# A change to a kernel

A Trainium2 kernel in raw Bass. Each change is traced through the code before it is run; then its result is given, and at the end why.

## The inputs

From the reference program:

~~~python
kernel_name = 'mk_adj_resnorm_d4_adj_r2_9f6244'
~~~

The reference program's inputs, by name, type and shape:

~~~text
x: float32 [64, 128, 128]
adj: float32 [128, 128]
L0_gnn_W1: float32 [128, 128]
L0_gnn_b1: float32 [128]
L0_gnn_W2: float32 [128, 128]
L0_gnn_b2: float32 [128]
L1_gnn_Wg0: float32 [128, 128]
L1_gnn_bg0: float32 [128]
L1_gnn_Wg1: float32 [128, 128]
L1_gnn_bg1: float32 [128]
L1_gnn_Wih: float32 [4, 512, 128]
L1_gnn_Whh: float32 [4, 512, 128]
L1_gnn_bih: float32 [4, 512]
L1_gnn_bhh: float32 [4, 512]
L2_gnn_W: float32 [128, 128]
L2_gnn_a: float32 [256, 1]
L3_gnn_W: float32 [128, 384]
~~~

## The kernel

This version passes the check below. Parts that the changes do not touch are left out, as marked.

~~~python
import concourse.bass as bass
from concourse import mybir
ALU = mybir.AluOpType
ACT = mybir.ActivationFunctionType
F32 = mybir.dt.float32
AX_X = mybir.AxisListType.X
N = 128
REFLECTIONS = N - 1
SHIFTS = 16
ROUNDS = 3
LOW, HIGH = -0.1251, 2.1253
SEEN = 3.0e-6
class Tally:
    def __init__(self, engine, semaphore):
        self.engine, self.semaphore, self.value = engine, semaphore, 0
    def done(self, instruction):
        instruction.then_inc(self.semaphore, 1)
        self.value = self.value + 1
        return self.value
    def until(self, value):
        self.engine.wait_ge(self.semaphore, value)
    def wait(self):
        self.engine.wait_ge(self.semaphore, self.value)
    def step(self, instruction):
        self.done(instruction)
        self.wait()
def spectral_basis(nc, sb, psum, sem, adj_dram, A, QT):
    tail_ident = sb("tail_ident", [N, 1 + N])
    tail = tail_ident[:, 0:1]
    ident = tail_ident[:, 1:1 + N]
    below = sb("below", [N, N])
    ones = sb("ones", [N, N])
    M = sb("M", [N, N + 1])
    E = sb("E", [N, N])
    D = sb("D", [N, N])
    small = sb("small", [N, 32])
    w_row = sb("w_row", [N, N + 1])
    z_scaled = sb("z_scaled", [N, N])
    p2 = sb("p2", [N, 2])
    next_row = sb("next_row", [N, N + 1])
    p_row = sb("p_row", [N, N])
    w_col = sb("w_col", [N, 1])
    tiny = sb("tiny", [N, 1])
    base = sb("base", [N, 2])
    pair = sb("pair", [N, 2])
    scrap = sb("scrap", [N, N])
    scrap2 = sb("scrap2", [N, N])
    tailP = psum("tailP", [N, 512])
    nextP = psum("nextP", [N, 512])
    productP = psum("productP", [N, 512])
    product_colP = psum("product_colP", [N, 512])
    zP = psum("zP", [N, 512])
# ... lines 53 to 55 left out
    dve = sem("dve_step")
# ... lines 57 to 61 left out
    lap_ready = sem("lap_ready")
    lapT_ready = sem("lapT_ready")
    table_ready = sem("table_ready")
    tail_ready = sem("tail_ready")
    matrix_ready = sem("matrix_ready")
    scaled_ready = sem("scaled_ready")
    z_scaled_ready = sem("z_scaled_ready")
    q_ready = sem("q_ready")
    beta_ready = sem("beta_ready")
    beta_next_ready = sem("beta_next_ready")
    gain_ready = sem("gain_ready")
    p_col_ready = sem("p_col_ready")
    scaled_p_ready = sem("scaled_p_ready")
    w_row_used = sem("w_row_used")
    norm_ready = sem("norm_ready")
    tail_row_ready = sem("tail_row_ready")
    next_row_ready = sem("next_row_ready")
    next_row_copied = sem("next_row_copied")
    product_ready = sem("product_ready")
    product_col_ready = sem("product_col_ready")
    w_ready = sem("w_ready")
    z_ready = sem("z_ready")
    diag_ready = sem("diag_ready")
    diag_row_ready = sem("diag_row_ready")
    def col(j, n=1):
        return small[:, j:j + n]
    (NORM, POSITIVE, NBETA, BETA, NHALF_WW, NGAIN, DEGREE, C2, NGW, PC, NGP, NUC, DEG, DI, SOME, EXPONENT, DIAG, ROWSUM,
     TABLE, WY, BETA_P, BETA_NEXT) = range(22)
    with nc.Block() as block:
        @block.sync
        def _(sp):
            sp.dma_start(A[:], adj_dram).then_inc(adj_in, 16)
        @block.gpsimd
        def _(pool):
            t = Tally(pool, pool_step)
            t.done(nc.gpsimd.memset(ident, 0.0))
            t.done(nc.gpsimd.memset(below[:], 1.0))
            t.done(nc.gpsimd.memset(ones[:], 1.0))
            t.done(nc.gpsimd.memset(tiny[:], 1e-30))
            t.done(nc.gpsimd.memset(E[:], 0.0))
            t.done(nc.gpsimd.memset(w_row[:, N:N + 1], 0.0))
            t.done(nc.gpsimd.memset(M[:, N:N + 1], 0.0))
            t.done(nc.gpsimd.memset(next_row[:, N:N + 1], 0.0))
            t.wait()
            t.done(nc.gpsimd.affine_select(out=ident, in_=ident, compare_op=ALU.not_equal, fill=1.0,
                                           base=0, pattern=[[-1, N]], channel_multiplier=1))
            t.done(nc.gpsimd.affine_select(out=below[:], in_=below[:], compare_op=ALU.is_gt, fill=0.0,
                                           base=0, pattern=[[-1, N]], channel_multiplier=1))
            t.wait()
            nc.gpsimd.memset(col(EXPONENT), -0.5).then_inc(masks_ready, 1)
            pool.wait_ge(deg_base, 1)
            nc.gpsimd.tensor_tensor(col(DI), col(DEG), col(EXPONENT), ALU.pow).then_inc(deg_root, 1)
            with pool.Fori(0, REFLECTIONS) as k:
                pool.wait_ge(z_scaled_ready, k + 1)
                nc.gpsimd.tensor_tensor(QT[:], QT[:], z_scaled[:], ALU.add).then_inc(q_ready, 1)
        @block.tensor
        def _(pe):
            pe.wait_ge(masks_ready, 1)
            pe.wait_ge(adj_in, 16)
            pe.matmul(zP[:, 0:1], A[:], ones[:, 0:1], start=True, stop=True).then_inc(colsum_ready, 1)
            pe.wait_ge(di_diag_ready, 1)
            pe.matmul(tailP[:, 0:N], ones[:], scrap[:], start=True, stop=True).then_inc(di_row_ready, 1)
            pe.wait_ge(lap_ready, 1)
            pe.transpose(nextP[:, 0:N], scrap2[:], ident).then_inc(lapT_ready, 1)
            with pe.Fori(0, REFLECTIONS) as k:
                now = pe.snap(k + 1)
                pe.wait_ge(tail_ready, now)
                tails = tail.to_broadcast([N, N])
                pe.matmul(tailP[:, 0:1 + N], tails, tail_ident[:], start=True, stop=True).then_inc(tail_row_ready, 1)
                pe.matmul(nextP[:, 0:N], pair[:, 1:2].to_broadcast([N, N]), ident, start=True,
                          stop=True).then_inc(next_row_ready, 1)
                pe.wait_ge(matrix_ready, now)
                pe.matmul(productP[:, 0:N], tails, M[:, 0:N], start=True, stop=True).then_inc(product_ready, 1)
                pe.matmul(product_colP[:, 0:1], M[:, 0:N], tail, start=True, stop=True).then_inc(product_col_ready, 1)
                pe.wait_ge(w_ready, now)
                pe.wait_ge(q_ready, now)
                pe.matmul(zP[:, 0:N], w_col[:, 0:1].to_broadcast([N, N]), QT[:], start=True,
                          stop=True).then_inc(z_ready, 1)
            pe.wait_ge(diag_ready, 1)
            pe.matmul(tailP[:, 0:N], ones[:], scrap[:], start=True, stop=True).then_inc(diag_row_ready, 1)
        @block.scalar
        def _(act):
            act.wait_ge(masks_ready, 1)
            nc.scalar.activation(col(TABLE), tiny[:], ACT.Sqrt).then_inc(table_ready, 1)
            act.wait_ge(table_ready, 1)
            with act.Fori(0, REFLECTIONS) as k:
                now = act.snap(k + 1)
                act.wait_ge(tail_row_ready, now)
                nc.scalar.activation(col(NORM), tailP[:, 0:1], ACT.Sqrt, bias=tiny[:])
                act.wait_ge(w_row_used, now)
                nc.scalar.activation(w_row[:, 0:N], tailP[:, 1:1 + N], ACT.Copy).then_inc(norm_ready, 1)
                act.wait_ge(next_row_ready, now)
                act.wait_ge(matrix_ready, now)
                nc.scalar.activation(next_row[:, 0:N], nextP[:, 0:N], ACT.Copy).then_inc(next_row_copied, 1)
                act.wait_ge(beta_ready, now)
                nc.scalar.activation(w_col[:], ident[:, bass.ds(now, 1)], ACT.Identity, scale=col(BETA),
                                     bias=tail).then_inc(w_ready, 1)
                nc.scalar.activation(col(BETA_NEXT), pair[:, 1:2], ACT.Copy, scale=col(BETA)).then_inc(beta_next_ready, 1)
                act.wait_ge(product_col_ready, now)
                act.wait_ge(beta_next_ready, now)
                nc.scalar.activation(col(PC), product_colP[:, 0:1], ACT.Identity, bias=col(BETA_NEXT)).then_inc(p_col_ready, 1)
                act.wait_ge(gain_ready, now)
                act.wait_ge(w_ready, now)
                nc.scalar.activation(col(NGW), w_col[:], ACT.Copy, scale=col(NGAIN)).then_inc(scaled_ready, 1)
                act.wait_ge(p_col_ready, now)
                nc.scalar.activation(col(NGP), col(PC), ACT.Copy, scale=col(NGAIN)).then_inc(scaled_p_ready, 1)
                act.wait_ge(z_ready, now)
                act.wait_ge(scaled_ready, now)
                nc.scalar.activation(z_scaled[:], zP[:, 0:N], ACT.Copy, scale=col(NGW)).then_inc(z_scaled_ready, 1)
        @block.vector
        def _(v):
            t = Tally(v, dve)
            V = nc.vector
            v.sem_inc(w_row_used, 1)
            v.wait_ge(masks_ready, 1)
            v.wait_ge(adj_in, 16)
            V.tensor_copy(QT[:], ident).then_inc(q_ready, 1)
            t.done(V.memset(productP[:, N:N + 1], 0.0))
            t.done(V.tensor_tensor_reduce(out=scrap[:], in0=A[:], in1=ident, scale=1.0, scalar=0.0,
# ... lines 181 to 183 left out
            t.step(V.scalar_tensor_tensor(col(DEGREE), col(ROWSUM), zP[:, 0:1], col(DIAG), ALU.add, ALU.subtract))
            V.tensor_scalar(col(DEG), col(DEGREE), 1.0e-30, None, ALU.max).then_inc(deg_base, 1)
            t.step(V.tensor_scalar(col(SOME), col(DEGREE), 0.0, None, ALU.is_gt))
            v.wait_ge(deg_root, 1)
            t.step(V.tensor_tensor(col(DI), col(DI), col(SOME), ALU.mult))
            V.tensor_scalar(scrap[:], ident, col(DI), None, ALU.mult).then_inc(di_diag_ready, 1)
            t.step(V.scalar_tensor_tensor(w_row[:, 0:N], ident, col(DEGREE), A[:], ALU.mult, ALU.subtract))
            v.wait_ge(di_row_ready, 1)
            V.scalar_tensor_tensor(scrap2[:], w_row[:, 0:N], col(DI), tailP[:, 0:N], ALU.mult, ALU.mult).then_inc(lap_ready, 1)
            v.wait_ge(lapT_ready, 1)
            t.step(V.tensor_tensor(scrap[:], scrap2[:], nextP[:, 0:N], ALU.add))
            V.tensor_scalar(M[:, 0:N], scrap[:], 0.5, None, ALU.mult).then_inc(matrix_ready, 1)
            v.wait_ge(matrix_ready, 1)
            t.done(V.tensor_copy(pair[:, 1:2], M[:, 1:2]))
            V.tensor_tensor(tail, M[:, 0:1], below[:, 0:1], ALU.mult).then_inc(tail_ready, 1)
            base_count, per = t.value, 12
            with v.Fori(0, REFLECTIONS) as k:
                t.value = base_count + k * per
                now = v.snap(k + 1)
                v.wait_ge(norm_ready, now)
                first = w_row[:, bass.ds(now, 1)]
                t.step(V.scalar_tensor_tensor(col(POSITIVE), first, 0.0, col(NORM), ALU.is_ge, ALU.mult))
                V.scalar_tensor_tensor(col(BETA), col(POSITIVE), 2.0, col(NORM), ALU.mult, ALU.subtract).then_inc(beta_ready, 1)
                t.step(V.scalar_tensor_tensor(col(NBETA), col(POSITIVE), -2.0, col(NORM), ALU.mult, ALU.add))
                half_ww = t.done(V.tensor_scalar(col(NHALF_WW), first, col(BETA), col(NBETA), ALU.add, ALU.mult))
                whole_row = t.done(V.tensor_tensor(first, first, col(BETA), ALU.add))
                t.until(half_ww)
                V.reciprocal(col(NGAIN), col(NHALF_WW)).then_inc(gain_ready, 1)
                v.wait_ge(next_row_copied, now)
                v.wait_ge(product_ready, now)
                p_near = t.done(V.scalar_tensor_tensor(p2[:], next_row[:, bass.ds(now, 2)], col(BETA),
                                                       productP[:, bass.ds(now, 2)], ALU.mult, ALU.add))
                t.until(whole_row)
                t.done(V.tensor_tensor_reduce(out=scrap[:], in0=productP[:, 0:N], in1=w_row[:, 0:N], scale=1.0, scalar=0.0,
                                              op0=ALU.mult, op1=ALU.add, accum_out=col(WY)))
                t.until(p_near)
                t.step(V.tensor_tensor(col(BETA_P), p2[:, 0:1], col(BETA), ALU.mult))
                v.wait_ge(gain_ready, now)
                c2 = t.done(V.tensor_scalar(col(C2), col(WY), col(BETA_P), col(NGAIN), ALU.add, ALU.mult))
                v.wait_ge(scaled_ready, now)
                t.done(V.scalar_tensor_tensor(base[:], p2[:], col(NGW), M[:, bass.ds(now, 2)], ALU.mult, ALU.add))
                v.wait_ge(scaled_p_ready, now)
                t.until(c2)
                t.step(V.scalar_tensor_tensor(col(NUC), col(NGW), col(C2), col(NGP), ALU.mult, ALU.add))
                t.step(V.scalar_tensor_tensor(pair[:], w_row[:, bass.ds(now, 2)], col(NUC), base[:], ALU.mult, ALU.add))
                V.tensor_tensor(tail, pair[:, 0:1], below[:, bass.ds(now, 1)], ALU.mult).then_inc(tail_ready, 1)
                V.scalar_tensor_tensor(M[:, 0:N], w_row[:, 0:N], col(NUC), M[:, 0:N], ALU.mult,
                                       ALU.add).then_inc(w_row_used, 1)
                t.step(V.scalar_tensor_tensor(p_row[:], next_row[:, 0:N], col(BETA), productP[:, 0:N], ALU.mult, ALU.add))
                v.wait_ge(w_row_used, v.snap(now + 1))
                V.scalar_tensor_tensor(M[:, 0:N], p_row[:], col(NGW), M[:, 0:N], ALU.mult, ALU.add).then_inc(matrix_ready, 1)
                V.tensor_copy(E[:, bass.ds(k, 1)], col(NBETA))
            t.value = base_count + REFLECTIONS * per
            v.wait_ge(matrix_ready, REFLECTIONS + 1)
            V.tensor_tensor(scrap[:], M[:, 0:N], ident, ALU.mult).then_inc(diag_ready, 1)
            v.wait_ge(diag_row_ready, 1)
            t.step(V.tensor_copy(D[:], tailP[:, 0:N]))
    return ident, ones, E, D
def reversed_columns(ap, n):
    (p_step, p), (step, _) = ap.ap
    return bass.AP(ap.tensor, ap.offset + (n - 1) * step, [[p_step, p], [-step, n]])
def spectral_vectors(nc, sb, psum, sem, ident, ones, E, D, QT, U, UT, constants):
# ... lines 246 to 262 left out
    small = sb("small2", [N, 16])
    a = sb("a", [N, N])
    Dd, Du, Rd, Ru = (sb(name, [N, N]) for name in ("pivot_down", "pivot_up", "inverse_pivot_down", "inverse_pivot_up"))
    gam = sb("gam", [N, N])
    hit = sb("hit", [N, N])
    upto = sb("upto", [N, N])
    F = sb("F", [N, N])
    G = sb("G", [N, N])
    Y = sb("Y", [N, N])
    Yb = sb("Yb", [N, N])
    YT = sb("YT", [N, N])
# ... lines 274 to 277 left out
    sumP = psum("sumP", [N, 512])
# ... lines 279 to 282 left out
    norm2_ready = sem("ynorm2_ready")
    norm_ready = sem("ynorm_ready")
# ... lines 285 to 288 left out
    (LO, H, C, RS, TOP, TOP2, NN, RT, RN, SCORE, SG, MID) = range(12)
    def col(j):
        return small[:, j:j + 1]
    load, turn, keep, mark = constants
    with nc.Block() as block:
        @block.sync
        def _(sp):
            load(sp)
        @block.gpsimd
        def _(pool):
            mark(pool)
            t = Tally(pool, pool_step)
            nc.gpsimd.iota(frac[:], [[1, SHIFTS]], base=1, channel_multiplier=0,
                           allow_small_or_imprecise_dtypes=True).then_inc(tables, 1)
            nc.gpsimd.iota(spread[:], [[1, SHIFTS]], base=1, channel_multiplier=SHIFTS,
                           allow_small_or_imprecise_dtypes=True).then_inc(tables, 1)
            nc.gpsimd.iota(order[:], [[1, N]], base=0, channel_multiplier=0,
                           allow_small_or_imprecise_dtypes=True).then_inc(tables, 1)
            nc.gpsimd.iota(rank[:], [[-1, N]], base=2 * N, channel_multiplier=0,
                           allow_small_or_imprecise_dtypes=True).then_inc(tables, 1)
            nc.gpsimd.iota(index[:], [[0, 1]], base=0, channel_multiplier=1,
                           allow_small_or_imprecise_dtypes=True).then_inc(tables, 1)
            nc.gpsimd.memset(weight[:, 0:1], 1.0e12).then_inc(tables, 1)
            nc.gpsimd.memset(weight[:, 1:2], 1.0e6).then_inc(tables, 1)
            nc.gpsimd.memset(weight[:, 2:3], 0.5).then_inc(tables, 1)
            nc.gpsimd.memset(Rd[:, N - 1:N], 0.0).then_inc(tables, 1)
            nc.gpsimd.memset(G[:], 0.0).then_inc(tables, 1)
        @block.tensor
        def _(pe):
            turn(pe)
            pe.wait_ge(passed_ready, 1)
            pe.matmul(outP[:, 0:1], a[:], ones[:, 0:1], start=True, stop=True).then_inc(passed_summed, 1)
            pe.wait_ge(y_ready, 1)
            pe.transpose(sumP[:, 0:N], Yb[:], ident).then_inc(yT_ready, 1)
            pe.wait_ge(yT_copied, 1)
            pe.matmul(outP[:, 0:N], QT, YT[:], start=True, stop=True)
            pe.matmul(outP[:, N:2 * N], YT[:], QT, start=True, stop=True).then_inc(u_ready, 1)
        @block.scalar
        def _(act):
            keep(act)
            act.wait_ge(norm2_ready, 1)
            nc.scalar.activation(col(RT), col(NN), ACT.Sqrt).then_inc(norm_ready, 1)
        @block.vector
        def _(v):
            V = nc.vector
            t = Tally(v, dve)
            v.wait_ge(tables, 10)
            t.step(V.tensor_tensor(nE2[:], E[:], E[:], ALU.mult))
# ... lines 337 to 422 left out
            V.tensor_tensor_reduce(out=F[:], in0=Y[:], in1=Y[:], scale=1.0, scalar=0.0, op0=ALU.mult, op1=ALU.add,
                                   accum_out=col(NN)).then_inc(norm2_ready, 1)
            v.wait_ge(norm_ready, 1)
            t.step(V.reciprocal(col(RN), col(RT)))
# ... lines 427 to 439 left out
            t.step(V.scalar_tensor_tensor(col(TOP2), Y[:, N - 1:N], -1.0e-8, col(SCORE), ALU.mult, ALU.subtract))
            t.step(V.tensor_scalar(col(SG), col(TOP2), 0.0, 2.0, ALU.is_ge, ALU.mult))
            t.step(V.tensor_scalar(col(SG), col(SG), -1.0, None, ALU.add))
            V.tensor_scalar(Yb[:], Y[:], col(SG), None, ALU.mult).then_inc(y_ready, 1)
            v.wait_ge(yT_ready, 1)
            V.tensor_copy(YT[:], sumP[:, 0:N]).then_inc(yT_copied, 1)
            v.wait_ge(u_ready, 1)
            V.tensor_copy(U[:], outP[:, 0:N])
            V.tensor_copy(UT[:], outP[:, N:2 * N])
B = 64
G = 4
SLOTS = 4
SKEW = 1
HEAD_STAGES = 4
TRIPS = B // (G * SLOTS)
H = 128
GATES = 4
PERIODS = 4
CONTIGUOUS_FROM = 3
HEADS = 4
HEAD = H // HEADS
PAIR = 2
MASKED = -1.0e30
EPS = 1.0e-5
ALPHA = 0.2
def load_constants(nc, sb, sb_here, psum, sem, d, A, ident, ones):
# ... lines 466 to 477 left out
    c["bias"] = sb("bias", [H, PERIODS * GATES])
# ... lines 479 to 489 left out
    WT = sb_here("WT", [H, H])
# ... lines 491 to 502 left out
    PG = PERIODS * GATES
# ... lines 504 to 514 left out
    def load(sp):
        for to, of in pieces:
            sp.dma_start(to, of).then_inc(loads, 16)
    def turn(pe):
        pe.wait_ge(loads, 16 * len(pieces))
        for k in range(2 * PERIODS):
            raw = (raw_x, raw_h)[k % 2]
            if k >= 4:
                pe.wait_ge(kept, k - 3)
            for g in range(GATES):
                last = pe.transpose(blockP[k % 4][:, g * H:(g + 1) * H], raw[:, (k // 2) * GATES + g, :], ident)
            last.then_inc(turned, 1)
        pe.wait_ge(kept, 2 * PERIODS)
        pe.transpose(blockP[0][:, 0:N], A[:], ident)
        pe.transpose(blockP[0][:, N:N + H], c["W"][:], ident)
        for part in range(2):
            last = pe.matmul(blockP[0][:, 2 * N:2 * N + PG], raw_b[:, part, :], ident[0:PG, 0:PG], start=part == 0,
                             stop=part == 1)
        last.then_inc(misc_turned, 1)
        pe.wait_ge(misc_kept, 2)
        pe.matmul(blockP[1][0:1, 0:N], ones[:, 0:1], c["adjT"][:], start=True, stop=True).then_inc(sums_ready, 1)
        pe.matmul(blockP[2][:, 0:2], WT[:], a12[:], start=True, stop=True).then_inc(wa_ready, 1)
        pe.wait_ge(sums_kept, 1)
        pe.matmul(blockP[3][:, 0:N], c["bg0"][:], sums[:], start=True, stop=True).then_inc(lift_ready, 1)
        pe.wait_ge(lift_kept, 1)
        pe.matmul(blockP[0][:, 0:H], lift[:], c["Wg1"][:], start=True, stop=False)
        pe.matmul(blockP[0][:, 0:H], ones[0:1, :], c["bg1"][0:1, :], start=False, stop=True).then_inc(lin1_bias_ready, 1)
    def keep(act):
        def copy(to, of, factor=1.0):
            return nc.scalar.activation(to, of, ACT.Copy, scale=factor)
# ... lines 545 to 562 left out
        copy(c["lin1_bias"][:], blockP[0][:, 0:H])
    def mark(pool):
        nc.gpsimd.memset(c["waited"][:], 0.0)
        nc.gpsimd.tensor_scalar(c["mask"][:], A[:], 0.0, MASKED, ALU.is_equal, ALU.mult)
    return c, (load, turn, keep, mark)
def layers(nc, sb, psum, sem, c, ident, U, UT, x_dram, out_dram):
    x4 = x_dram.rearrange("(t s g) n d -> t s n g d", s=SLOTS, g=G)
    out4 = out_dram.rearrange("(t s g) n d -> t s n g d", s=SLOTS, g=G)
    GH = G * H
    def tiles(name, shape):
        return [sb(f"{name}_{s}", shape) for s in range(SLOTS)]
# ... lines 574 to 579 left out
    HT = tiles("HT", [H, G, N])
# ... lines 581 to 587 left out
    S = tiles("S", [N, PAIR, G, N])
    ST = tiles("ST", [N, PAIR, G, N])
# ... lines 590 to 603 left out
    P = [[psum(f"P{s}{b}", [N, 512]) for b in range(2)] for s in range(SLOTS)]
    named = {}
    def S_(name):
        if name not in named:
            named[name] = sem(name)
        return named[name]
# ... lines 610 to 614 left out
    I, F_, G_, O = range(GATES)
    banks_of = {I: 0, G_: 0, F_: 1, O: 1}
    total_norms = 4
    def windows(p):
        return N // p
    def gate_place(s, p, t, gate):
        n = G * windows(p)
        if p == 1:
            return P[s][{I: 0, G_: 1, O: 0}[gate]][:, 0:n]
        at = {I: 0, G_: 1, F_: 0, O: 1}[gate] * n
        return P[s][banks_of[gate]][:, at:at + n]
    def positions(s, p, t):
        w = windows(p)
        return HT[s][:, :, t:t + p * (w - 1) + 1:p]
    def sources(s, p, t):
        if p < CONTIGUOUS_FROM:
            return positions(s, p, t)
        return spread_windows(s, p)[:, t]
    def spread_windows(s, p):
        w = windows(p)
        return (t1, t2)[p - CONTIGUOUS_FROM][s][:, 0:p * G * w].rearrange("h (t g w) -> h t g w", t=p, g=G)
    def grid(tile, s, p):
        w = windows(p)
        return tile[s][:, 0:G * w].rearrange("h (g w) -> h g w", g=G)
    def flat(tile, s):
        return tile[s][:].rearrange("n g h -> n (g h)")
    def grouped(tile, s):
        return tile[s][:].rearrange("n (g h) -> n g h", g=G)
# ... lines 643 to 655 left out
    def rank(occurrences, k, s):
        return [entry for entry in order if entry[0] in occurrences].index((occurrences[k], s)) + 1
    def run(engine, stage):
        for name, s in head:
            stage(s, 0, name)
        with engine.Fori(0, TRIPS - 1) as i:
            following = engine.snap(i + 1)
            for _, _, (name, s), ahead in body:
                stage(s, following if ahead else i, name)
        for name, s in rest:
            stage(s, TRIPS - 1, name)
    def waiter(engine):
        def at(name, occurrences, k, s, trip):
            engine.wait_ge(S_(name), trip * (len(occurrences) * SLOTS) + rank(occurrences, k, s))
        def on(name, s, trip):
            engine.wait_ge(S_(name), trip * SLOTS + (s + 1))
        def on_step(name, p, t, s, trip):
            what = "cell" if name in ("cell_tanh_ready", "h_ready") else "gates"
            first = "output" if name in ("gates_fo_ready", "acts_o_ready") else what
            at(name, [(first, 1, 0)] + [(what, *step) for step in steps[1:]], steps.index((p, t)), s, trip)
        def on_later(name, p, t, s, trip):
            at(name, [("gates", *step) for step in later], later.index((p, t)), s, trip)
        def on_norm(name, layer, s, trip):
            if name == "sum_ready":
                at(name, ["back", "sequence_back", "attend", "heads_turned"], layer, s, trip)
            else:
                at(name, [f"norm_{n}" for n in range(total_norms)], layer, s, trip)
        def on_windows(p, s, trip):
            at("windows_ready", [("cell", n - 1, n - 2) for n in range(CONTIGUOUS_FROM, PERIODS + 1)], p - CONTIGUOUS_FROM,
               s, trip)
        def on_pair(name, r, s, trip):
            what = {"masked": "scores", "tops": "scores", "tops_ready": "scores", "scores_ready": "scores",
                    "probs_ready": "softmax", "mixed_ready": "mixed", "mixed_copied": "mixed"}.get(name, "probs_turned")
            at(name, [(what, n) for n in range(HEADS // PAIR)], r, s, trip)
        return on, on_step, on_later, on_norm, on_pair, on_windows
    with nc.Block() as block:
        @block.sync
        def _(sp):
            on = waiter(sp)[0]
            for s in range(SLOTS):
                sp.dma_start(xin[s][:], x4[0, s]).then_inc(x_in[s], 16)
            with sp.Fori(0, TRIPS - 1) as i:
                following = sp.snap(i + 1)
                for s in range(SLOTS):
                    on("x_used", s, i)
                    sp.dma_start(xin[s][:], x4[bass.ds(following, 1), s].squeeze(0)).then_inc(x_in[s], 16)
                for s in range(SLOTS):
                    on("y_ready", s, i)
                    sp.dma_start(out4[bass.ds(i, 1), s].squeeze(0), y[s][:]).then_inc(y_out[s], 16)
            for s in range(SLOTS):
                on("y_ready", s, TRIPS - 1)
                sp.dma_start(out4[TRIPS - 1, s], y[s][:]).then_inc(y_out[s], 16)
            for s in range(SLOTS):
                sp.wait_ge(y_out[s], 16 * TRIPS + 16)
        @block.gpsimd
        def _(pool):
            _, on_step, _, on_norm, _, _ = waiter(pool)
            nc.gpsimd.memset(minus_half[:], -0.5).then_inc(constant_ready, 1)
            pool.wait_ge(constant_ready, 1)
            def stage(s, trip, name):
                if str(name).startswith("norm_"):
                    on_norm("variance_ready", int(name[-1]), s, trip)
                    nc.gpsimd.tensor_tensor(rstd[s][:], variance[s][:], minus_half[:], ALU.pow).then_inc(S_("rstd_ready"), 1)
                    on_norm("rstd_ready", int(name[-1]), s, trip)
                    nc.gpsimd.tensor_tensor(shift[s][:], nmean[s][:], rstd[s][:], ALU.mult).then_inc(S_("shift_ready"), 1)
                elif name[0] == "cell" and name[2] == name[1] - 1 and CONTIGUOUS_FROM <= name[1] + 1 <= PERIODS:
                    p = name[1] + 1
                    on_step("h_ready", p - 1, p - 2, s, trip)
                    pool.sem_inc(S_("windows_begun"), 1)
                    nc.gpsimd.tensor_copy(spread_windows(s, p),
                                          HT[s][:, :, 0:p * windows(p)].rearrange("h g (w t) -> h t g w", t=p)
                                          ).then_inc(S_("windows_ready"), 1)
            run(pool, stage)
        @block.tensor
        def _(pe):
            on, on_step, on_later, _, on_pair, on_windows = waiter(pe)
            def each(out, lhs, rhs):
                for b in range(G):
                    last = pe.matmul(out[:, b * H:(b + 1) * H], lhs(b), rhs(b), start=True, stop=True)
                return last
            def turn(out, of):
                for b in range(G):
                    last = pe.transpose(out[:, b * H:(b + 1) * H], of(b), ident)
                return last
            def stage(s, trip, name):
# ... lines 741 to 828 left out
                elif name == "values":
                    on("q_copied", s, trip)
                    each(P[s][0], lambda b: xT[s][:, b, :], lambda b: c["Wqkv"][:, 2 * H:3 * H]).then_inc(S_("v_ready"), 1)
                elif name[0] == "scores":
                    r = name[1]
# ... lines 834 to 863 left out
        def _(act):
            A_ = nc.scalar
            on, on_step, on_later, on_norm, on_pair, _ = waiter(act)
            def copy(to, of, name, s):
                A_.activation(to, of, ACT.Identity).then_inc(S_(name), 1)
            def stage(s, trip, name):
                if str(name).startswith("apply_"):
# ... lines 871 to 882 left out
                elif name == "hidden":
                    on("hidden_ready", s, trip)
                    A_.activation(t2[s][:], P[s][1][:], ACT.Relu, bias=c["b1"][:]).then_inc(S_("hidden_relu"), 1)
                elif name == "mix":
                    on("mix_ready", s, trip)
# ... lines 888 to 894 left out
                    def squash(gate, tile):
                        k = (p - 1) * GATES + gate
                        bias, scale = (c["bias"], 1.0) if gate == G_ else (c["half_bias"], 0.5)
                        return A_.activation(tile[s][:, 0:m], gate_place(s, p, t, gate), ACT.Tanh, bias=bias[:, k:k + 1],
                                             scale=scale)
# ... lines 900 to 908 left out
                elif name[0] == "cell":
                    _, p, t = name
                    m = G * windows(p)
                    on_step("cell_ready", p, t, s, trip)
                    A_.activation(gg[s][:, 0:m], cell[s][:, 0:m], ACT.Tanh, scale=0.5).then_inc(S_("cell_tanh_ready"), 1)
                elif name == "turn_2":
                    on("x2_turned", s, trip)
# ... lines 916 to 955 left out
        def _(v):
            V = nc.vector
            on, on_step, on_later, on_norm, on_pair, _ = waiter(v)
            def signal(instruction, name, s):
                instruction.then_inc(S_(name), 1)
# ... lines 961 to 964 left out
                def link(instruction, name):
                    signal(instruction, name, s)
                    on(name, s, trip)
# ... lines 968 to 1080 left out
def program(nc, d, out):
    from contextlib import ExitStack
    with ExitStack() as whole:
        def sb_of(stack):
            return lambda name, shape: stack.enter_context(nc.sbuf_tensor(name, shape, F32))
        def psum_of(stack):
            return lambda name, shape: stack.enter_context(nc.psum_tensor(name, shape, F32))
        def sem_of(stack):
            def get(name):
                used.append(stack.enter_context(nc.semaphore(name)))
                return used[-1]
            return get
        used = []
        def clear_semaphores():
            with nc.Block() as block:
                @block.gpsimd
                def _(pool):
                    for semaphore in used:
                        pool.sem_clear(semaphore)
            used.clear()
        sb = sb_of(whole)
        A = sb("A", [N, N])
        QT = sb("QT", [N, N])
        U = sb("U", [N, N])
        UT = sb("UT", [N, N])
# ... lines 1106 to 1114 left out
NAMES = ("x", "adj", "L0_gnn_W1", "L0_gnn_b1", "L0_gnn_W2", "L0_gnn_b2", "L1_gnn_Wg0", "L1_gnn_bg0", "L1_gnn_Wg1",
         "L1_gnn_bg1", "L1_gnn_Wih", "L1_gnn_Whh", "L1_gnn_bih", "L1_gnn_bhh", "L2_gnn_W", "L2_gnn_a", "L3_gnn_W")
def kernel(**inputs):
    import numpy as np
    import concourse.bacc as bacc
    from concourse.bass_utils import run_bass_kernel_spmd
    nc = bacc.Bacc("TRN2", target_bir_lowering=False, num_devices=1)
    arrays = {name: np.ascontiguousarray(inputs[name]) for name in NAMES}
    d = {name: nc.dram_tensor(name, a.shape, F32, kind="ExternalInput").ap() for name, a in arrays.items()}
    out = nc.dram_tensor("out", arrays["x"].shape, F32, kind="ExternalOutput").ap()
    program(nc, d, out)
    r = run_bass_kernel_spmd(nc, [arrays], core_ids=[0])
    return r.results[0]["out"]
~~~

## The check

Each version is built for the chip and then run in the instruction-level simulator with its race detector on. The run must end, and the outputs must be finite and agree with the reference within bounds. A version can fail by a data race, a semaphore race, a deadlock, NaN or inf, wrong values, a read of memory that it has not written, or a refusal by the build. The simulator fills memory that was never written with NaN and refuses most reads of bytes that still belong to an earlier tile.

## Change 1, to the kernel above

~~~diff
--- before.py
+++ after.py
@@ -10,6 +10,8 @@
 ROUNDS = 3
 LOW, HIGH = -0.1251, 2.1253
 SEEN = 3.0e-6
+SPARK = 1.0e-12
+CLOSED = 1.0e25
 class Tally:
     def __init__(self, engine, semaphore):
         self.engine, self.semaphore, self.value = engine, semaphore, 0
@@ -30,25 +32,25 @@
     ident = tail_ident[:, 1:1 + N]
     below = sb("below", [N, N])
     ones = sb("ones", [N, N])
-    M = sb("M", [N, N + 1])
+    M = sb("M", [N, N])
     E = sb("E", [N, N])
     D = sb("D", [N, N])
     small = sb("small", [N, 32])
-    w_row = sb("w_row", [N, N + 1])
+    square_row = [sb(f"square_row_{j}", [N, 1 + N]) for j in range(2)]
     z_scaled = sb("z_scaled", [N, N])
-    p2 = sb("p2", [N, 2])
-    next_row = sb("next_row", [N, N + 1])
-    p_row = sb("p_row", [N, N])
-    w_col = sb("w_col", [N, 1])
+    v_col = sb("v_col", [N, 1])
     tiny = sb("tiny", [N, 1])
-    base = sb("base", [N, 2])
-    pair = sb("pair", [N, 2])
+    spark = sb("spark", [N, N + 1])
+    closed = sb("closed", [N, N])
+    divisors = sb("divisors", [N, 2])
+    inverses = sb("inverses", [N, 2])
+    open_tail = sb("open_tail", [N, 1])
     scrap = sb("scrap", [N, N])
     scrap2 = sb("scrap2", [N, N])
     tailP = psum("tailP", [N, 512])
-    nextP = psum("nextP", [N, 512])
     productP = psum("productP", [N, 512])
     product_colP = psum("product_colP", [N, 512])
+    p_rowP = psum("p_rowP", [N, 512])
     zP = psum("zP", [N, 512])
     masks_ready = sem("masks_ready")
     pool_step = sem("pool_step")
@@ -67,26 +69,30 @@
     scaled_ready = sem("scaled_ready")
     z_scaled_ready = sem("z_scaled_ready")
     q_ready = sem("q_ready")
+    norm_ready = sem("norm_ready")
     beta_ready = sem("beta_ready")
-    beta_next_ready = sem("beta_next_ready")
+    v_ready = sem("v_ready")
+    row_copied = sem("row_copied")
     gain_ready = sem("gain_ready")
-    p_col_ready = sem("p_col_ready")
-    scaled_p_ready = sem("scaled_p_ready")
-    w_row_used = sem("w_row_used")
-    norm_ready = sem("norm_ready")
+    beta_m_ready = sem("beta_m_ready")
+    scaled_beta_ready = sem("scaled_beta_ready")
     tail_row_ready = sem("tail_row_ready")
-    next_row_ready = sem("next_row_ready")
-    next_row_copied = sem("next_row_copied")
+    open_tail_ready = sem("open_tail_ready")
     product_ready = sem("product_ready")
     product_col_ready = sem("product_col_ready")
-    w_ready = sem("w_ready")
+    p_row_ready = sem("p_row_ready")
     z_ready = sem("z_ready")
     diag_ready = sem("diag_ready")
     diag_row_ready = sem("diag_row_ready")
     def col(j, n=1):
         return small[:, j:j + n]
-    (NORM, POSITIVE, NBETA, BETA, NHALF_WW, NGAIN, DEGREE, C2, NGW, PC, NGP, NUC, DEG, DI, SOME, EXPONENT, DIAG, ROWSUM,
-     TABLE, WY, BETA_P, BETA_NEXT) = range(22)
+    (NORM, SIGN, BETA, NTAU, COEF, Q, G, BETA_M, NGV, NGV_BETA, NGP, NU, DEGREE, DEG, DI, SOME, EXPONENT, DIAG, ROWSUM,
+     TABLE) = range(20)
+    def every_reflection(engine, reflect):
+        with engine.Fori(0, REFLECTIONS // 2) as j:
+            for parity in range(2):
+                reflect(j * 2 + parity, parity)
+        reflect(REFLECTIONS - 1, 0)
     with nc.Block() as block:
         @block.sync
         def _(sp):
@@ -99,9 +105,7 @@
             t.done(nc.gpsimd.memset(ones[:], 1.0))
             t.done(nc.gpsimd.memset(tiny[:], 1e-30))
             t.done(nc.gpsimd.memset(E[:], 0.0))
-            t.done(nc.gpsimd.memset(w_row[:, N:N + 1], 0.0))
-            t.done(nc.gpsimd.memset(M[:, N:N + 1], 0.0))
-            t.done(nc.gpsimd.memset(next_row[:, N:N + 1], 0.0))
+            t.done(nc.gpsimd.memset(spark[:], 0.0))
             t.wait()
             t.done(nc.gpsimd.affine_select(out=ident, in_=ident, compare_op=ALU.not_equal, fill=1.0,
                                            base=0, pattern=[[-1, N]], channel_multiplier=1))
@@ -111,9 +115,13 @@
             nc.gpsimd.memset(col(EXPONENT), -0.5).then_inc(masks_ready, 1)
             pool.wait_ge(deg_base, 1)
             nc.gpsimd.tensor_tensor(col(DI), col(DEG), col(EXPONENT), ALU.pow).then_inc(deg_root, 1)
-            with pool.Fori(0, REFLECTIONS) as k:
-                pool.wait_ge(z_scaled_ready, k + 1)
+            def reflect(k, parity):
+                now = pool.snap(k + 1)
+                pool.wait_ge(tail_ready, now)
+                nc.gpsimd.tensor_tensor(open_tail[:], tail, below[:, bass.ds(now, 1)], ALU.mult).then_inc(open_tail_ready, 1)
+                pool.wait_ge(z_scaled_ready, now)
                 nc.gpsimd.tensor_tensor(QT[:], QT[:], z_scaled[:], ALU.add).then_inc(q_ready, 1)
+            every_reflection(pool, reflect)
         @block.tensor
         def _(pe):
             pe.wait_ge(masks_ready, 1)
@@ -122,21 +130,21 @@
             pe.wait_ge(di_diag_ready, 1)
             pe.matmul(tailP[:, 0:N], ones[:], scrap[:], start=True, stop=True).then_inc(di_row_ready, 1)
             pe.wait_ge(lap_ready, 1)
-            pe.transpose(nextP[:, 0:N], scrap2[:], ident).then_inc(lapT_ready, 1)
-            with pe.Fori(0, REFLECTIONS) as k:
+            pe.transpose(productP[:, 0:N], scrap2[:], ident).then_inc(lapT_ready, 1)
+            def reflect(k, parity):
                 now = pe.snap(k + 1)
                 pe.wait_ge(tail_ready, now)
                 tails = tail.to_broadcast([N, N])
                 pe.matmul(tailP[:, 0:1 + N], tails, tail_ident[:], start=True, stop=True).then_inc(tail_row_ready, 1)
-                pe.matmul(nextP[:, 0:N], pair[:, 1:2].to_broadcast([N, N]), ident, start=True,
-                          stop=True).then_inc(next_row_ready, 1)
                 pe.wait_ge(matrix_ready, now)
-                pe.matmul(productP[:, 0:N], tails, M[:, 0:N], start=True, stop=True).then_inc(product_ready, 1)
-                pe.matmul(product_colP[:, 0:1], M[:, 0:N], tail, start=True, stop=True).then_inc(product_col_ready, 1)
-                pe.wait_ge(w_ready, now)
+                pe.matmul(productP[:, 0:N], tails, M[:], start=True, stop=True).then_inc(product_ready, 1)
+                pe.matmul(product_colP[:, 0:1], M[:], tail, start=True, stop=True).then_inc(product_col_ready, 1)
+                pe.wait_ge(v_ready, now)
+                reflector = v_col[:, 0:1].to_broadcast([N, N])
+                pe.matmul(p_rowP[:, 0:N], reflector, M[:], start=True, stop=True).then_inc(p_row_ready, 1)
                 pe.wait_ge(q_ready, now)
-                pe.matmul(zP[:, 0:N], w_col[:, 0:1].to_broadcast([N, N]), QT[:], start=True,
-                          stop=True).then_inc(z_ready, 1)
+                pe.matmul(zP[:, 0:N], reflector, QT[:], start=True, stop=True).then_inc(z_ready, 1)
+            every_reflection(pe, reflect)
             pe.wait_ge(diag_ready, 1)
             pe.matmul(tailP[:, 0:N], ones[:], scrap[:], start=True, stop=True).then_inc(diag_row_ready, 1)
         @block.scalar
@@ -144,39 +152,33 @@
             act.wait_ge(masks_ready, 1)
             nc.scalar.activation(col(TABLE), tiny[:], ACT.Sqrt).then_inc(table_ready, 1)
             act.wait_ge(table_ready, 1)
-            with act.Fori(0, REFLECTIONS) as k:
+            def reflect(k, parity):
                 now = act.snap(k + 1)
                 act.wait_ge(tail_row_ready, now)
-                nc.scalar.activation(col(NORM), tailP[:, 0:1], ACT.Sqrt, bias=tiny[:])
-                act.wait_ge(w_row_used, now)
-                nc.scalar.activation(w_row[:, 0:N], tailP[:, 1:1 + N], ACT.Copy).then_inc(norm_ready, 1)
-                act.wait_ge(next_row_ready, now)
+                nc.scalar.activation(square_row[parity][:], tailP[:, 0:1 + N], ACT.Copy).then_inc(row_copied, 1)
+                nc.scalar.activation(col(NORM), tailP[:, 0:1], ACT.Sqrt, bias=tiny[:]).then_inc(norm_ready, 1)
+                act.wait_ge(beta_ready, now)
                 act.wait_ge(matrix_ready, now)
-                nc.scalar.activation(next_row[:, 0:N], nextP[:, 0:N], ACT.Copy).then_inc(next_row_copied, 1)
-                act.wait_ge(beta_ready, now)
-                nc.scalar.activation(w_col[:], ident[:, bass.ds(now, 1)], ACT.Identity, scale=col(BETA),
-                                     bias=tail).then_inc(w_ready, 1)
-                nc.scalar.activation(col(BETA_NEXT), pair[:, 1:2], ACT.Copy, scale=col(BETA)).then_inc(beta_next_ready, 1)
-                act.wait_ge(product_col_ready, now)
-                act.wait_ge(beta_next_ready, now)
-                nc.scalar.activation(col(PC), product_colP[:, 0:1], ACT.Identity, bias=col(BETA_NEXT)).then_inc(p_col_ready, 1)
+                nc.scalar.activation(col(BETA_M), M[:, bass.ds(now, 1)], ACT.Copy, scale=col(BETA)).then_inc(beta_m_ready, 1)
+                nc.scalar.activation(E[:, bass.ds(k, 1)], col(BETA), ACT.Copy, scale=-1.0)
+                act.wait_ge(v_ready, now)
                 act.wait_ge(gain_ready, now)
-                act.wait_ge(w_ready, now)
-                nc.scalar.activation(col(NGW), w_col[:], ACT.Copy, scale=col(NGAIN)).then_inc(scaled_ready, 1)
-                act.wait_ge(p_col_ready, now)
-                nc.scalar.activation(col(NGP), col(PC), ACT.Copy, scale=col(NGAIN)).then_inc(scaled_p_ready, 1)
+                nc.scalar.activation(col(NGV), v_col[:], ACT.Copy, scale=col(NTAU)).then_inc(scaled_ready, 1)
+                act.wait_ge(scaled_ready, now)
+                nc.scalar.activation(col(NGV_BETA), col(NGV), ACT.Copy, scale=col(BETA)).then_inc(scaled_beta_ready, 1)
                 act.wait_ge(z_ready, now)
-                act.wait_ge(scaled_ready, now)
-                nc.scalar.activation(z_scaled[:], zP[:, 0:N], ACT.Copy, scale=col(NGW)).then_inc(z_scaled_ready, 1)
+                nc.scalar.activation(z_scaled[:], zP[:, 0:N], ACT.Copy, scale=col(NGV)).then_inc(z_scaled_ready, 1)
+            every_reflection(act, reflect)
         @block.vector
         def _(v):
             t = Tally(v, dve)
             V = nc.vector
-            v.sem_inc(w_row_used, 1)
             v.wait_ge(masks_ready, 1)
             v.wait_ge(adj_in, 16)
             V.tensor_copy(QT[:], ident).then_inc(q_ready, 1)
-            t.done(V.memset(productP[:, N:N + 1], 0.0))
+            t.done(V.tensor_scalar(spark[:, 0:N], ident, SPARK, None, ALU.mult))
+            t.step(V.tensor_scalar(closed[:], below[:], -CLOSED, CLOSED, ALU.mult, ALU.add))
+            t.done(V.tensor_scalar(closed[:], closed[:], 1.0, None, ALU.max))
             t.done(V.tensor_tensor_reduce(out=scrap[:], in0=A[:], in1=ident, scale=1.0, scalar=0.0,
                                           op0=ALU.mult, op1=ALU.add, accum_out=col(DIAG)))
             t.step(V.reduce_sum(col(ROWSUM), A[:], AX_X))
@@ -187,55 +189,59 @@
             v.wait_ge(deg_root, 1)
             t.step(V.tensor_tensor(col(DI), col(DI), col(SOME), ALU.mult))
             V.tensor_scalar(scrap[:], ident, col(DI), None, ALU.mult).then_inc(di_diag_ready, 1)
-            t.step(V.scalar_tensor_tensor(w_row[:, 0:N], ident, col(DEGREE), A[:], ALU.mult, ALU.subtract))
+            t.step(V.scalar_tensor_tensor(scrap2[:], ident, col(DEGREE), A[:], ALU.mult, ALU.subtract))
             v.wait_ge(di_row_ready, 1)
-            V.scalar_tensor_tensor(scrap2[:], w_row[:, 0:N], col(DI), tailP[:, 0:N], ALU.mult, ALU.mult).then_inc(lap_ready, 1)
+            V.scalar_tensor_tensor(scrap2[:], scrap2[:], col(DI), tailP[:, 0:N], ALU.mult, ALU.mult).then_inc(lap_ready, 1)
             v.wait_ge(lapT_ready, 1)
-            t.step(V.tensor_tensor(scrap[:], scrap2[:], nextP[:, 0:N], ALU.add))
-            V.tensor_scalar(M[:, 0:N], scrap[:], 0.5, None, ALU.mult).then_inc(matrix_ready, 1)
+            t.step(V.tensor_tensor(scrap[:], scrap2[:], productP[:, 0:N], ALU.add))
+            V.tensor_scalar(M[:], scrap[:], 0.5, None, ALU.mult).then_inc(matrix_ready, 1)
             v.wait_ge(matrix_ready, 1)
-            t.done(V.tensor_copy(pair[:, 1:2], M[:, 1:2]))
-            V.tensor_tensor(tail, M[:, 0:1], below[:, 0:1], ALU.mult).then_inc(tail_ready, 1)
-            base_count, per = t.value, 12
-            with v.Fori(0, REFLECTIONS) as k:
+            V.scalar_tensor_tensor(tail, M[:, 0:1], below[:, 0:1], spark[:, 1:2], ALU.mult, ALU.add).then_inc(tail_ready, 1)
+            base_count, per = t.value, 10
+            def reflect(k, parity):
                 t.value = base_count + k * per
                 now = v.snap(k + 1)
+                after = v.snap(k + 2)
+                square, v_row = square_row[parity][:, 0:1], square_row[parity][:, 1:1 + N]
+                first = square_row[parity][:, bass.ds(after, 1)]
+                v.wait_ge(row_copied, now)
+                t.step(V.tensor_scalar(col(SIGN), first, 0.0, 2.0, ALU.is_ge, ALU.mult))
                 v.wait_ge(norm_ready, now)
-                first = w_row[:, bass.ds(now, 1)]
-                t.step(V.scalar_tensor_tensor(col(POSITIVE), first, 0.0, col(NORM), ALU.is_ge, ALU.mult))
-                V.scalar_tensor_tensor(col(BETA), col(POSITIVE), 2.0, col(NORM), ALU.mult, ALU.subtract).then_inc(beta_ready, 1)
-                t.step(V.scalar_tensor_tensor(col(NBETA), col(POSITIVE), -2.0, col(NORM), ALU.mult, ALU.add))
-                half_ww = t.done(V.tensor_scalar(col(NHALF_WW), first, col(BETA), col(NBETA), ALU.add, ALU.mult))
+                V.scalar_tensor_tensor(col(BETA), col(SIGN), 1.0, col(NORM), ALU.subtract, ALU.mult).then_inc(beta_ready, 1)
+                v.wait_ge(beta_ready, now)
+                t.done(V.scalar_tensor_tensor(divisors[:, 0:1], first, col(BETA), square, ALU.add, ALU.mult))
+                both = t.done(V.tensor_scalar(divisors[:, 1:2], closed[:, bass.ds(now, 1)], col(BETA), None, ALU.mult))
+                V.scalar_tensor_tensor(v_col[:], ident[:, bass.ds(now, 1)], col(BETA), tail, ALU.mult, ALU.add).then_inc(v_ready, 1)
+                t.until(both)
+                inverted = t.done(V.reciprocal(inverses[:], divisors[:]))
                 whole_row = t.done(V.tensor_tensor(first, first, col(BETA), ALU.add))
-                t.until(half_ww)
-                V.reciprocal(col(NGAIN), col(NHALF_WW)).then_inc(gain_ready, 1)
-                v.wait_ge(next_row_copied, now)
+                t.until(inverted)
+                V.scalar_tensor_tensor(col(NTAU), inverses[:, 0:1], -1.0, col(BETA), ALU.mult, ALU.mult).then_inc(gain_ready, 1)
                 v.wait_ge(product_ready, now)
-                p_near = t.done(V.scalar_tensor_tensor(p2[:], next_row[:, bass.ds(now, 2)], col(BETA),
-                                                       productP[:, bass.ds(now, 2)], ALU.mult, ALU.add))
                 t.until(whole_row)
-                t.done(V.tensor_tensor_reduce(out=scrap[:], in0=productP[:, 0:N], in1=w_row[:, 0:N], scale=1.0, scalar=0.0,
-                                              op0=ALU.mult, op1=ALU.add, accum_out=col(WY)))
-                t.until(p_near)
-                t.step(V.tensor_tensor(col(BETA_P), p2[:, 0:1], col(BETA), ALU.mult))
+                t.done(V.tensor_tensor_reduce(out=scrap[:], in0=productP[:, 0:N], in1=v_row, scale=inverses[:, 0:1], scalar=0.0,
+                                              op0=ALU.mult, op1=ALU.add, accum_out=col(COEF)))
+                v.wait_ge(product_col_ready, now)
+                t.step(V.scalar_tensor_tensor(col(Q), product_colP[:, 0:1], inverses[:, 1:2], spark[:, bass.ds(after, 1)],
+                                              ALU.mult, ALU.subtract))
+                v.wait_ge(open_tail_ready, now)
+                V.scalar_tensor_tensor(tail, open_tail[:], col(COEF), col(Q), ALU.mult, ALU.subtract).then_inc(tail_ready, 1)
                 v.wait_ge(gain_ready, now)
-                c2 = t.done(V.tensor_scalar(col(C2), col(WY), col(BETA_P), col(NGAIN), ALU.add, ALU.mult))
+                v.wait_ge(beta_m_ready, now)
+                t.done(V.tensor_scalar(col(NGP), product_colP[:, 0:1], col(BETA_M), col(NTAU), ALU.add, ALU.mult))
+                v.wait_ge(p_row_ready, now)
+                parts = t.done(V.scalar_tensor_tensor(col(G), p_rowP[:, bass.ds(now, 1)], col(NTAU), col(COEF), ALU.mult,
+                                                      ALU.subtract))
                 v.wait_ge(scaled_ready, now)
-                t.done(V.scalar_tensor_tensor(base[:], p2[:], col(NGW), M[:, bass.ds(now, 2)], ALU.mult, ALU.add))
-                v.wait_ge(scaled_p_ready, now)
-                t.until(c2)
-                t.step(V.scalar_tensor_tensor(col(NUC), col(NGW), col(C2), col(NGP), ALU.mult, ALU.add))
-                t.step(V.scalar_tensor_tensor(pair[:], w_row[:, bass.ds(now, 2)], col(NUC), base[:], ALU.mult, ALU.add))
-                V.tensor_tensor(tail, pair[:, 0:1], below[:, bass.ds(now, 1)], ALU.mult).then_inc(tail_ready, 1)
-                V.scalar_tensor_tensor(M[:, 0:N], w_row[:, 0:N], col(NUC), M[:, 0:N], ALU.mult,
-                                       ALU.add).then_inc(w_row_used, 1)
-                t.step(V.scalar_tensor_tensor(p_row[:], next_row[:, 0:N], col(BETA), productP[:, 0:N], ALU.mult, ALU.add))
-                v.wait_ge(w_row_used, v.snap(now + 1))
-                V.scalar_tensor_tensor(M[:, 0:N], p_row[:], col(NGW), M[:, 0:N], ALU.mult, ALU.add).then_inc(matrix_ready, 1)
-                V.tensor_copy(E[:, bass.ds(k, 1)], col(NBETA))
+                half = t.done(V.scalar_tensor_tensor(M[:], p_rowP[:, 0:N], col(NGV), M[:], ALU.mult, ALU.add))
+                v.wait_ge(scaled_beta_ready, now)
+                t.until(parts)
+                t.step(V.scalar_tensor_tensor(col(NU), col(NGV_BETA), col(G), col(NGP), ALU.mult, ALU.add))
+                V.scalar_tensor_tensor(M[:], v_row, col(NU), M[:], ALU.mult, ALU.add).then_inc(matrix_ready, 1)
+            every_reflection(v, reflect)
             t.value = base_count + REFLECTIONS * per
             v.wait_ge(matrix_ready, REFLECTIONS + 1)
-            V.tensor_tensor(scrap[:], M[:, 0:N], ident, ALU.mult).then_inc(diag_ready, 1)
+            V.tensor_tensor(scrap[:], M[:], ident, ALU.mult).then_inc(diag_ready, 1)
             v.wait_ge(diag_row_ready, 1)
             t.step(V.tensor_copy(D[:], tailP[:, 0:N]))
     return ident, ones, E, D
~~~

### Trace

1. The diff in order.
   - Constants `SPARK`, `CLOSED` are added.
   - `M` shrinks to [N, N]. `w_row`, `p2`, `next_row`, `p_row`, `w_col`, `base`, `pair` go. `square_row` (two of [N, 129]), `v_col`, `spark` [N, 129], `closed`, `divisors`, `inverses`, `open_tail` come.
   - PSUM: `nextP` goes and `p_rowP` comes.
   - Semaphores: `v_ready`, `row_copied`, `beta_m_ready`, `scaled_beta_ready`, `open_tail_ready`, `p_row_ready` come. `w_row_used`, `next_row_*`, `p_col_ready`, `scaled_p_ready`, `w_ready`, `beta_next_ready` go.
   - `every_reflection` runs 63 pairs plus one single reflection.
   - Pool computes `open_tail`. PE adds the `p_rowP` product. ACT writes `square_row`, `BETA_M`, `E`, `NGV`, `NGV_BETA`.
   - Vector has a new body and `per = 10`.

2. Space. PSUM still has five [N, 512] fp32 tensors in this function, one 2 KiB bank each. SBUF growth is a few hundred bytes per partition, which is small.

3. Loop and indices. `REFLECTIONS // 2` is 63, so k covers 0..125, and the last call has k = 126. `now` ends at 127 and `after` at 128. `spark` and `square_row` have 129 columns, so index 128 is in bounds. `closed`, `below` and `ident` are read at most at 127. Column 128 of `spark` comes from the Pool memset.

4. Does the algebra hold? `tailP` is the square norm followed by the tail, so column `after` is tail[now]. With beta = sign·norm, `divisors[:, 0:1]` is (first + beta)·norm², whose reciprocal is tau/beta. Column `now` of HMH is −(1/beta)(M·tail − tau·v·(v·M·tail)). That matches `open_tail*COEF - Q` on open rows. For closed rows `closed` is 1e25, so Q is negligible. With a tail of only 1e-12, the divisor is about 2e-36 and its reciprocal 5e35, both finite in fp32. `E` receives −beta, as before.

5. `tail` is rewritten at k. Its readers are three PE products, Pool and `v_col`. Vector has passed `norm_ready`, `product_ready`, `product_col_ready` and `open_tail_ready` by then, so the write is ordered after the PE products and Pool.

6. `v_col` is rewritten at k+1 while the `zP` product of k may read it. Vector first waits on `row_copied` of k+1. ACT issues that after `act.wait_ge(z_ready, now)` of k. That closes it.

7. `square_row[parity]` is rewritten by ACT at k+2 while Vector reads `v_row` in the last M update of k. The tail of k+2 is issued only after `product_ready` of k+1, which PE raises after `matrix_ready` from trip k. Ordered.

8. BETA is read by ACT for `BETA_M`, `E` and `NGV_BETA`. Vector waits on `beta_m_ready` and `scaled_beta_ready` of k before it finishes k. The `E` write sits between these on ACT, whose queue the Trainium skill's PSUM page gives as strict FIFO. `NGV` and `z_scaled` are each held through `gain_ready` or `q_ready`.

9. Deadlock? Pool runs `open_tail` of k+1 after the QT add of k, which needs `z_scaled` of k. That needs PE's `zP` of k and `q_ready` at k+1, which Pool gave at k−1 (or the initial copy gave). No edge leads back to Vector's trip k+1. No cycle.

10. Does `per = 10` agree with the increments on `dve` in one reflection? Those made through `t.done` or `t.step`:
   - SIGN 1
   - `divisors[:, 0:1]` 2
   - `both` 3
   - `inverted` 4
   - `whole_row` 5
   - the reduction into COEF 6
   - Q 7
   - NGP 8
   - `parts` 9
   - `half` 10
   - NU 11

   BETA, `v_col`, NTAU, `tail` and the final M update use their own semaphores. The count is 11. The old body gives POSITIVE, NBETA, half_ww, whole_row, p_near, WY, BETA_P, c2, base, NUC, pair, p_row = 12, equal to its `per`. The new constant is therefore one short.

11. Trip k = 0 with base B: `t.value = B`. SIGN waits for B+1 and NU waits for B+11. All are right. The semaphore stands at B+11.

12. Trip k = 1: `t.value = base_count + k * per` gives B+10. `t.step(... col(SIGN) ...)` adds one and waits for B+11. NU of trip 0 has already brought the semaphore there, so the wait passes before SIGN of trip 1 completes. The next data instruction is BETA, which reads `col(SIGN)`. Between them stands only `v.wait_ge(norm_ready, now)`, which ACT raises without regard to SIGN. The vector page of the Trainium skill says the drain does not make a same-engine read-after-write safe: a [P, 1] result can be read stale. The read is unordered with the write.

13. More of trip 1: `both` is recorded as B+13, but real completion of `both` is B+14. `t.until(both)` passes when only `divisors[:, 0:1]` is done, so `reciprocal` reads `divisors[:, 1:2]` unordered. NU is waited at B+21 but completes at B+22, so the last M update reads NU unordered.

14. Middle trip, k = 60: the real count at entry is B+660 against B+600 assumed. Every `dve` wait in the trip asks at most B+611 and passes at once. At k = 126 the gap is 126. The `wait_ge` form never overshoots, so the short constant weakens waits and cannot hang.

15. Could another semaphore cover SIGN → BETA? `row_copied` is waited before SIGN. `norm_ready` of this trip is raised by ACT without regard to SIGN. `beta_ready` comes after the read. Nothing covers it. All increments of `dve` come from Vector in order, so the matter is data left unordered by a satisfied wait, not an ambiguous increment.

16. Operands: `scale=inverses[:, 0:1]` in `tensor_tensor_reduce` is a per-partition operand where 1.0 stood. The Trainium skill permits [P, 1] scalars in general but does not name this instruction, so a small refusal risk remains. The new PSUM reads by Vector use one PSUM tensor each.

17. Weighing: the certain fault is `per = 10` against 11 increments. It is first met at trip k = 1, where BETA reads SIGN with no effective wait, followed by the `divisors` and NU reads. Wrong values would only follow from that. The builder's view of the scale operand is secondary. The forecast is a data race in SBUF on `small`, column SIGN.

Verdict before the run: it fails with a data race (chance of passing: 4 in 100).

### Result

The version failed with a data race.

~~~text
RaceCondition: Single-core race (core 0)
READ(small) without proper synchronization with prior op WRITE(small) which is DVE instruction #35, but this READ is only synchronized with DVE instructions through #33.
Prior Instruction I-336 : DVE TensorScalarPtr out=[dt.float32@small_set+1:[[32, 128], [1, 1]]] in=[dt.float32@square_row_1_set:R[DVE_tmp_341][[129, 128], [1, 1]], 0, 2] op0=AluOpType.is_ge reverse0=False op1=AluOpType.mult reverse1=False apply_transpose=False is_tensor_scalar_addr=False is_scalar_tensor_tensor=False is_tensor_tensor_scan=False negate_second_output=False  update:S[dve_step]++1
Current Instruction I-349 : DVE TensorScalarPtr wait:S[norm_ready]>=R[DVE_tmp_271] out=[dt.float32@small_set+2:[[32, 128], [1, 1]]] in=[dt.float32@small_set+1:[[32, 128], [1, 1]], 1, dt.float32@small_set:[[32, 128], [1, 1]]] op0=AluOpType.subtract reverse0=False op1=AluOpType.mult reverse1=False apply_transpose=False is_tensor_scalar_addr=False is_scalar_tensor_tensor=True is_tensor_tensor_scan=False negate_second_output=False  update:S[beta_ready]++1
~~~

## Trying a fix

Steps 10 and 12 found this fault. The message's prior I-336 is SIGN of k = 1, reading `square_row_1` and raising `dve_step`; current I-349 is BETA, waiting only on `norm_ready`. Synchronization reaches DVE #33, not SIGN's #35. The stride `per` must match the 11 increments.

~~~diff
--- before.py
+++ after.py
@@ -198,5 +198,5 @@
             v.wait_ge(matrix_ready, 1)
             V.scalar_tensor_tensor(tail, M[:, 0:1], below[:, 0:1], spark[:, 1:2], ALU.mult, ALU.add).then_inc(tail_ready, 1)
-            base_count, per = t.value, 10
+            base_count, per = t.value, 11
             def reflect(k, parity):
                 t.value = base_count + k * per
~~~

With `per` at 11, every `dve` wait of a reflection asks for the count its producer really brings, including SIGN, `both` and NU, and the total after the last reflection agrees. Should the count of 11 be too high, the kernel would hang, but the eleven printed increments are unconditional. No space is added. The remaining risk is a fault the race hid, chiefly accuracy with `SPARK` and `CLOSED`; the orderings recounted for `tail`, `v_col`, `square_row` and M hold. Chance of passing: 87 in 100.

The patched version passed the check.

The pass confirms that 11 is the stride the printed body needs and that no second fault hid behind the race in the simulator; the patched version was not run on a chip. It cures the fault: each `dve` wait again asks for its own trip's increment. Nothing of the change is given up and no order is added beyond what the waits were written to give. The printed code shows no other place with the same slip.

## Why change 1 failed

The deciding rule is that `wait_ge` passes on any value already reached, so a tally that restarts too low turns each wait into one on an older increment. It comes from the code. Before the change the body made 12 increments against a `per` of 12, which kept every wait on its own trip.

On a chip. The fault would likely do harm (not run). The Trainium skill's vector page says that the drain does not protect a same-engine read-after-write, and that a [P, 1] result used as the next op's scalar is read stale. NU feeds the last M update in that way.

The trace in hindsight. Steps 10 and 12 decided it, and their counts hold against the code.

The message confirms the first pair, SIGN into BETA. The further unordered reads of step 13 are shown by no run, since the check stopped at the first. The doubt in step 16 over `scale=inverses[:, 0:1]` is settled for build and simulator, because the patched version keeps that operand. Its pass also agrees with the bounds of step 3, the algebra of step 4, the orderings of steps 5 to 8 and the absence of a cycle in step 9. Step 8 leaned on the ACT queue's order for the `E` read.

To carry over. When a loop body that resets a software tally by `base + k * per` is rewritten, recount every increment of that semaphore in one trip against `per`. A constant that is too small hangs nothing, and lets waits from the second trip on pass on increments older than their own, of an earlier trip or of the same one.
